# Two-layer graph network: normalised neighbour sums, then gated messages with a GRU

A Trainium2 kernel in raw Bass, and a series of changes to it. Each change is traced through the code, then its result is given.

In each of `NB` steps, as many as there are blocks of 128 nodes, gpsimd gathers `TPB` source-row tiles, the vector engine builds `select` masks, and the tensor engine sums the selected rows into a PSUM window that `add_sums` adds into `agg`. In layer 0 the first `RAW` steps gather raw rows of `x` and normalise them on the vector and scalar engines; during these steps the same engines also normalise `x` chunk by chunk into `h0_table`, from which the later `table_step` calls gather finished rows. Each layer-0 step i from 2 on also runs the node work of block i - 2: convolution, residual, normalisation, projection, and the `keep_ad` write that replaces that block of `adx`. Layer 1 gathers messages from `msg_table`, gates them, applies a GRU and a batch normalisation, and stores the output. Semaphores with running counts order the engines, and two parities of many buffers alternate.

## The inputs

The reference program's inputs, by name, type and shape:

~~~text
x: float32 [12500, 128]
src: int32 [212500]
dst: int32 [212500]
L0_gnn_w_s: float32 [128, 128]
L0_gnn_w_n: float32 [128, 128]
L1_gnn_W_msg: float32 [128, 128]
L1_gnn_b_msg: float32 [128]
L1_gnn_W_att: float32 [256, 1]
L1_gnn_b_att: float32 [1]
L1_gnn_W_ih: float32 [384, 128]
L1_gnn_b_ih: float32 [384]
L1_gnn_W_hh: float32 [384, 128]
L1_gnn_b_hh: float32 [384]
L1_gnn_gamma: float32 [128]
L1_gnn_beta: float32 [128]
~~~

## The kernel

This version passes the check below. Parts that the changes do not touch are left out, as marked.

~~~python
from contextlib import ExitStack
import concourse.bass as bass
from concourse import mybir
P = 128
D = 128
TPB = 17
STRIDE = 8
MARGIN = 64
ROW1 = 144
LN_EPS = 1e-5
BN_EPS = 1e-5
OFF = float(1 << 20)
GROUPS = ((0, 4), (4, 8), (8, 12), (12, TPB))
STEP_EDGES = TPB * P
ALU = mybir.AluOpType
ACT = mybir.ActivationFunctionType
AX = mybir.AxisListType
F32 = mybir.dt.float32
I32 = mybir.dt.int32
def pairs(eng, count, body, last_apart=False):
    turns = count // 2
    end = turns - 1 if last_apart and turns > 1 else turns
    body(0, 0, True)
    body(1, 1, True)
    if end > 1:
        with eng.Fori(1, end, 1) as turn:
            body(turn * 2, 0, False)
            body(turn * 2 + 1, 1, False)
    if end < turns:
        body(count - 2, 0, False)
        body(count - 1, 1, False)
def gnn_program(nc, x, src, dst, w_s, w_n, w_msg, b_msg, w_att, b_att, w_ih, b_ih, w_hh, b_hh,
                gamma, beta, out):
    N = x.shape[0]
    E = src.shape[0]
    NB = -(-N // P)
    assert NB % 2 == 0 and -(-E // STEP_EDGES) == NB and STRIDE * TPB >= P
    TAIL = N - (NB - 1) * P
    EFULL = E // STEP_EDGES
    ETAIL = E - EFULL * STEP_EDGES
    COLS = MARGIN + NB * P + MARGIN
    LB = 7 if NB % 14 == 0 else NB // 2
    NCH = NB // LB
    TILES = NB * TPB
    TURNS = -(-TPB // 4)
    WIN = STRIDE * (TPB - 1) + P
    PAD0 = EFULL // 32 * 32
    SLOTS = [(j0 + (j0 > 0), j1 + 1) for j0, j1 in GROUPS]
    EDGE_DMAS = ((PAD0 > 0) + EFULL - PAD0 + (ETAIL > 0))
    RAW = min(4 + NCH, NB)
    h0_table = nc.dram_tensor("h0_table", [NB * P, D], F32, kind="Internal").ap()
    msg_table = nc.dram_tensor("msg_table", [NB * P, ROW1], F32, kind="Internal").ap()
    x1_rows = nc.dram_tensor("x1_rows", [NB * P, D], F32, kind="Internal").ap()
    h1t_blocks = nc.dram_tensor("h1t_blocks", [NB, D, P], F32, kind="Internal").ap()
    ctx = ExitStack()
    with ctx:
        def sb(name, shape, dt=F32):
            return ctx.enter_context(nc.sbuf_tensor(name, shape, dt))
        def sem(name):
            return ctx.enter_context(nc.semaphore(name))
        agg = sb("agg", [P, COLS])
        adx = sb("adx", [P, COLS])
        srcT = sb("srcT", [P, NB + 2, TPB], I32)
        dstT = sb("dstT", [P, NB, TPB])
        idx = sb("idx", [P, 2, TPB], I32)
        rows = sb("rows", [P, 2, TPB, ROW1])
        win = sb("win", [P, TPB, P])
        select = sb("select", [P, 2, TPB, P])
        gate = sb("gate", [P, TPB, P])
        ident = sb("ident", [P, P])
        ones = sb("ones", [P, P])
# ... lines 72 to 118 left out
        STAGED = 4 * STEP_EDGES
# ... lines 120 to 127 left out
        ps = ctx.enter_context(nc.psum_tensor("ps", [P, 8, 512], F32))
# ... lines 129 to 138 left out
        def block_cols(k, w=P):
            return bass.ds(k * P + MARGIN, w)
# ... lines 141 to 204 left out
        n0_h1T = sem("n0_h1T")
        n0_proj = sem("n0_proj")
        n0_msg = sem("n0_msg")
        n0_ad = sem("n0_ad")
        n1_gates = sem("n1_gates")
        n1_rz = sem("n1_rz")
        n1_rh = sem("n1_rh")
        n1_pre = sem("n1_pre")
        n1_cand = sem("n1_cand")
        n1_diff = sem("n1_diff")
        n1_zd = sem("n1_zd")
        n1_hnew = sem("n1_hnew")
        n1_bst = sem("n1_bst")
        bn_dve = sem("bn_dve")
        bn_std = sem("bn_std")
        y_scaled = sem("y_scaled")
        y_turned = sem("y_turned")
        y_added = sem("y_added")
        def adx_chunk(c, b):
            return adx[:, bass.ds(c * (LB * D) + (MARGIN + b * D), D)]
        def raw_and_table_steps(eng, raw_step, table_step):
            pairs(eng, NCH + 2, raw_step)
            for i in range(NCH + 2, RAW):
                raw_step(i, i % 2, False, False)
            if RAW < NB:
                with eng.Fori(RAW // 2, NB // 2, 1) as turn:
                    table_step(turn * 2, 0)
                    table_step(turn * 2 + 1, 1)
        block = ctx.enter_context(nc.Block())
        @block.sync
        def _(sp):
            for to, of, landed in ((e_src_i, src, src_in), (e_dst_i, dst, dst_in)):
                if PAD0:
                    sp.dma_start(to[0:PAD0, :], of[0:PAD0 * STEP_EDGES].rearrange(
                        "(p n) -> p n", n=STEP_EDGES)).then_inc(landed, 16)
                sp.wait_ge(pads_set, 1)
                for q in range(PAD0, EFULL + (ETAIL > 0)):
                    n = STEP_EDGES if q < EFULL else ETAIL
                    sp.dma_start(to[q:q + 1, 0:n], of[q * STEP_EDGES:q * STEP_EDGES + n].rearrange(
                        "(p n) -> p n", p=1)).then_inc(landed, 16)
            for c in range(NCH):
                full = LB if c < NCH - 1 else LB - 1
                if full:
                    sp.dma_start(
                        adx[:, MARGIN + c * LB * D:MARGIN + (c * LB + full) * D].rearrange(
                            "p (b f) -> p b f", f=D),
                        x[c * LB * P:(c * LB + full) * P, :].rearrange("(b p) f -> p b f", p=P),
                    ).then_inc(x_in, 16)
            sp.dma_start(adx[0:TAIL, MARGIN + (NB - 1) * D:MARGIN + NB * D],
                         x[(NB - 1) * P:N, :]).then_inc(x_in, 16)
            for to, of in ((weight_s[:], w_s), (weight_n[:], w_n), (weight_m[:, 0:D], w_msg),
                           (weight_m[:, D:D + 1], w_att[0:D, :]), (att_d[:], w_att[D:2 * D, :]),
                           (w_in[:, 0:3, :], w_ih.rearrange("(g p) d -> p g d", p=P)),
                           (w_in[:, 3:6, :], w_hh.rearrange("(g p) d -> p g d", p=P)),
                           (b_row[:, 0:D], b_msg.rearrange("(a d) -> a d", a=1)),
                           (b_row[:, D:D + 1], b_att.rearrange("(a d) -> a d", a=1)),
                           (b_cols[:, 0:3], b_ih.rearrange("(g p) -> p g", p=P)),
                           (b_cols[:, 3:6], b_hh.rearrange("(g p) -> p g", p=P)),
                           (b_cols[:, 6:7], gamma.rearrange("(p a) -> p a", a=1)),
                           (b_cols[:, 7:8], beta.rearrange("(p a) -> p a", a=1))):
                sp.dma_start(to, of, allow_slow_non_contiguous=True).then_inc(weights_in, 16)
            def nodes0(k, par, table=False):
                sp.wait_ge(n0_x1, k + 1)
                sp.dma_start(x1_rows[bass.ds(k * P, P), :], x1b[:, par]).then_inc(x1_out[par], 16)
                sp.wait_ge(n0_h1T, k + 1)
                sp.dma_start(h1t_blocks[bass.ds(k, 1)].rearrange("a f n -> f (a n)"),
                             h1T[:, par]).then_inc(h1t_out[par], 16)
                sp.wait_ge(n0_msg, k + 1)
                sp.dma_start(msg_table[bass.ds(k * P, P), :], msgb[:, par]).then_inc(msg_out[par], 16)
                if table:
                    sp.wait_ge(chunk_normed, k + 1)
                    sp.dma_start(h0_table[bass.ds(k * (LB * P), LB * P), :].rearrange(
                        "(b p) f -> p b f", p=P), h0s[:, par]).then_inc(h0_out[par], 16)
            with sp.Fori(0, NCH // 2, 1) as turn:
                nodes0(turn * 2, 0, True)
                nodes0(turn * 2 + 1, 1, True)
            with sp.Fori(NCH // 2, NB // 2, 1) as turn:
                nodes0(turn * 2, 0)
                nodes0(turn * 2 + 1, 1)
            for c in range(2):
                sp.wait_ge(x1_out[c], 16 * (NB // 2))
                sp.wait_ge(h1t_out[c], 16 * (NB // 2))
            def load_h1(k, par):
                sp.dma_start(h1T[:, par], h1t_blocks[bass.ds(k, 1)].rearrange("a f n -> f (a n)")
                             ).then_inc(h1t_in[par], 16)
            load_h1(0, 0)
            load_h1(1, 1)
            def nodes1(k, par, first):
                last = isinstance(k, int) and k >= NB - 2
                if not last:
                    sp.wait_ge(n1_diff, k + 1)
                    load_h1(k + 2, par)
                sp.wait_ge(att_ready[-1], NB if last else k + 2)
                sp.dma_start(adx[:, block_cols(k)], x1_rows[bass.ds(k * P, P), :]).then_inc(x1_in[par], 16)
            pairs(sp, NB, nodes1, last_apart=True)
            def store_y(c, par, first):
                sp.wait_ge(y_added, c + 1)
                last = isinstance(c, int) and c == NCH - 1
                full = LB - 1 if last else LB
                if full:
                    sp.dma_start(out[bass.ds(c * (LB * P), full * P), :].rearrange("(b p) f -> p b f", p=P),
                                 out_s[:, par, 0:full, :]).then_inc(y_out[par], 16)
                if last:
                    sp.dma_start(out[(NB - 1) * P:N, :], out_s[0:TAIL, par, LB - 1, :]
                                 ).then_inc(y_out[par], 16)
            pairs(sp, NCH, store_y, last_apart=True)
            sp.wait_ge(y_out[0], 16 * (NCH // 2))
            sp.wait_ge(y_out[1], 16 * (NCH // 2 + (1 if LB > 1 else 0)))
        @block.gpsimd
        def _(pool):
# ... lines 315 to 324 left out
            def gathers(layer, i, par, table, width):
                pool.wait_ge(idx_ready, i + (layer * NB + 1)).then_inc(own_waits, 1)
                for j in range(TPB):
                    pool.indirect_dma_start(
                        out=rows[:, par, j, 0:width], out_offset=None, in_=table,
                        in_offset=bass.IndirectOffsetOnAxis(ap=idx[:, par, j:j + 1], axis=0)
                    ).then_inc(gathered[par * TPB + j], 16)
            def general(layer, table, width):
                with pool.If(bad):
                    with pool.Fori(0, TILES, 1) as t:
                        pool.wait_ge(gen_idx, t + (layer * TILES + 1)).then_inc(own_waits, 1)
                        pool.indirect_dma_start(
                            out=gen_row[:, 0:width], out_offset=None, in_=table,
                            in_offset=bass.IndirectOffsetOnAxis(ap=gen_src[:, 0:1], axis=0)
                        ).then_inc(gen_gathered, 16)
                    pool.nop()
# ... lines 341 to 344 left out
            general(0, x, D)
            with pool.Fori(1, RAW // 2, 1) as turn:
                gathers(0, turn * 2, 0, x, D)
                gathers(0, turn * 2 + 1, 1, x, D)
            if RAW < NB:
                for c in range(2):
                    pool.wait_ge(h0_out[c], 16 * (NCH // 2))
                with pool.Fori(RAW // 2, NB // 2, 1) as turn:
                    gathers(0, turn * 2, 0, h0_table, D)
                    gathers(0, turn * 2 + 1, 1, h0_table, D)
            for c in range(2):
                pool.wait_ge(msg_out[c], 16 * (NB // 2))
            general(1, msg_table, ROW1)
            with pool.Fori(0, NB // 2, 1) as turn:
                gathers(1, turn * 2, 0, msg_table, ROW1)
                gathers(1, turn * 2 + 1, 1, msg_table, ROW1)
        @block.scalar
        def _(act):
            act.wait_ge(flag_ready, 1)
            bad = act.value_load(bad_i[0:1, 0:1], min_val=0, max_val=1)
            act.wait_ge(weights_ready, 1)
            with act.If(bad):
                with act.Fori(0, TILES, 1) as n:
                    act.wait_ge(gen_ln_dve, n * 4 + 2)
                    nc.scalar.activation(gen_ln[:, 8:9], gen_ln[:, 7:8], ACT.Sqrt, bias=eps[:, 0:1]
# ... lines 370 to 373 left out
                act.nop()
            def root(i, g, own_only=False):
                a, b = (0, 1) if own_only else SLOTS[g]
                act.wait_ge(var_ready[g], i + 1)
                nc.scalar.activation(row_std[:, a:b], row_mv[:, a:b, 1], ACT.Sqrt, bias=eps[:, 0:1]
                                     ).then_inc(std_ready[g], 1)
            def norm(i, par, g, own_only=False):
                act.wait_ge(shift_ready[g], i + 1)
                if g == 0:
                    last = nc.scalar.activation(h0b[:, par], adx[:, block_cols(i)], ACT.Relu,
                                                bias=row_shift[:, 0:1], scale=row_rstd[:, 0:1])
                if not own_only:
                    for j in range(*GROUPS[g]):
                        last = nc.scalar.activation(rows[:, par, j, 0:D], rows[:, par, j, 0:D], ACT.Relu,
                                                    bias=row_shift[:, j + 1:j + 2],
                                                    scale=row_rstd[:, j + 1:j + 2])
                last.then_inc(rows_normed[g], 1)
            def keep_h0(i, par):
                act.wait_ge(n0_turned, i + 1)
                nc.scalar.copy(h0T[:, par], ps_t[:, 0:P]).then_inc(n0_h0T, 1)
            def chunk_root(c):
                act.wait_ge(chunk_var, c + 1)
                nc.scalar.activation(chunk_sc[:, 0], chunk_mv[:, :, 1], ACT.Sqrt, bias=eps[:, 0:1]
                                     ).then_inc(chunk_std, 1)
            def chunk_norm(c, par):
                act.wait_ge(chunk_shift, c + 1)
                if not (isinstance(c, int) and c < 2):
                    act.wait_ge(h0_out[par], (c - par) * 8)
                for b in range(LB):
                    last = nc.scalar.activation(
                        h0s[:, par, b, :], adx_chunk(c, b), ACT.Relu,
                        bias=chunk_sc[:, 2, b:b + 1], scale=chunk_sc[:, 1, b:b + 1])
                last.then_inc(chunk_normed, 1)
            def keep_sums(k, par):
                act.wait_ge(sums_added[0], NB if isinstance(k, int) and k == NB - 1 else k + 2)
                nc.scalar.copy(aggs[:, par], agg[:, block_cols(k)]).then_inc(n0_agg, 1)
            def std0(k, par):
                act.wait_ge(n0_var, k + 1)
                nc.scalar.activation(nst[:, par, 8:9], nst[:, par, 7:8], ACT.Sqrt, bias=eps[:, 0:1]
                                     ).then_inc(n0_std, 1)
            def keep_h1(k, par):
                act.wait_ge(n0_hT, k + 1)
                if not (isinstance(k, int) and k < 2):
                    act.wait_ge(h1t_out[par], (k - par) * 8)
                nc.scalar.activation(h1T[:, par], ps_h, ACT.Relu).then_inc(n0_h1T, 1)
            def keep_ad(k, par):
                act.wait_ge(n0_proj, k + 1)
                nc.scalar.activation(adx[:, block_cols(k)], ps_a, ACT.Identity,
                                     bias=b_all[:, D:D + 1]).then_inc(n0_ad, 1)
            def raw_step(i, par, first, build=True):
                if not first:
                    keep_sums(i - 2, par)
                root(i, 0)
                root(i, 1)
                norm(i, par, 0)
                root(i, 2)
                norm(i, par, 1)
                if build and not first:
                    chunk_root(i - 2)
                root(i, 3)
                if not first:
                    std0(i - 2, par)
                norm(i, par, 2)
                if not first:
                    keep_h1(i - 2, par)
                norm(i, par, 3)
                if build and not first:
                    chunk_norm(i - 2, par)
                    act.wait_ge(chunk_normed, i - 1)
                if not first:
                    keep_ad(i - 2, par)
                keep_h0(i, par)
            def table_step(i, par):
                keep_sums(i - 2, par)
                root(i, 0, True)
                norm(i, par, 0, True)
                std0(i - 2, par)
                keep_h0(i, par)
                keep_h1(i - 2, par)
                keep_ad(i - 2, par)
            raw_and_table_steps(act, raw_step, table_step)
            for stage in (keep_sums, std0, keep_h1, keep_ad):
                stage(NB - 2, 0)
                stage(NB - 1, 1)
            act.wait_ge(n0_ad, NB)
            with act.If(bad):
                with act.Fori(0, TILES, 1) as t:
                    act.wait_ge(gen_gathered, t * 16 + 16 * (TILES + 1))
                    with act.Fori(0, NB, 1) as k:
                        act.wait_ge(gen_add, t * NB + (k + TILES * NB))
                        nc.scalar.activation(gate[:, 0], adx[:, block_cols(k)], ACT.Sigmoid,
# ... lines 465 to 467 left out
            def gates1(k, par):
                act.wait_ge(n1_gates, k + 1)
                nc.scalar.activation(rz[:, par, 0], ps_g1[par][:, 0:P], ACT.Sigmoid, bias=b_rz[:, 0:1])
                nc.scalar.activation(rz[:, par, 1], ps_g1[par][:, P:2 * P], ACT.Sigmoid, bias=b_rz[:, 1:2]
                                     ).then_inc(n1_rz, 1)
            def cand1(k, par):
                act.wait_ge(n1_pre, k + 1)
                nc.scalar.activation(tmp[:, par, 2], tmp[:, par, 1], ACT.Tanh, bias=b_cols[:, 2:3]
                                     ).then_inc(n1_cand, 1)
            def step1(i, par, first):
                for g, (j0, j1) in enumerate(GROUPS):
                    if g == 0 and not (isinstance(i, int) and i == 0):
                        act.wait_ge(att_ready[-1], i)
                    for j in range(j0, j1):
# ... lines 482 to 485 left out
                    last.then_inc(gate_ready[g], 1)
                    if not first and g == 1:
                        gates1(i - 2, par)
                    if not first and g == 2:
                        cand1(i - 2, par)
            pairs(act, NB, step1)
            for stage in (gates1, cand1):
                stage(NB - 2, 0)
# ... lines 494 to 497 left out
            def scale(c, par, first):
                if not first:
                    act.wait_ge(y_turned, c - 1)
                nc.scalar.activation(y_s[:, par], agg[:, bass.ds(c * (LB * P) + MARGIN, LB * P)].rearrange(
                    "p (b n) -> p b n", n=P), ACT.Identity, bias=bn[:, 5:6], scale=bn[:, 4:5]
                ).then_inc(y_scaled, 1)
            pairs(act, NCH, scale)
        @block.vector
        def _(dve):
# ... lines 507 to 526 left out
            def turned_tiles():
                for q in range(0, TPB, 4):
                    n = turned[0]
                    turned[0] += 1
                    dve.wait_ge(edges_turned, n + 1)
                    yield q, min(4, TPB - q), ps[:, n % 2, :].rearrange("p (j s) -> p j s", s=P)
            for q, m, got in turned_tiles():
                v.tensor_copy(srcT[:, 0:NB, q:q + m].rearrange("p s j -> p j s"), got[:, 0:m, 0:NB]
# ... lines 535 to 549 left out
            v.tensor_reduce(flags[0:NB, 0:1], in_window, AX.X, ALU.max)
            v.tensor_reduce(flags[0:NB, 1:2], in_window, AX.X, ALU.min).then_inc(setup_dve, 1)
            dve.wait_ge(setup_dve, 5)
            v.tensor_scalar(flags[0:NB, 2:3], flags[0:NB, 0:1], float(P - MARGIN - 1), None, ALU.is_gt)
# ... lines 554 to 558 left out
            dve.wait_ge(flag_sum, 1)
            v.tensor_scalar(flags[:, 5:6], ps_w[:, 0:1], 1.0, None, ALU.min).then_inc(setup_dve, 1)
            dve.wait_ge(setup_dve, 8)
            v.tensor_copy(bad_i[:], flags[0:1, 5:6])
# ... lines 563 to 620 left out
            def add_sums(layer, i, par, first):
                dve.wait_ge(sums_ready[layer], i + 1)
                if not (isinstance(i, int) and i == 0):
                    dve.wait_ge(sums_added[layer], i)
                to = agg[:, bass.ds(i * P, WIN)]
                v.tensor_tensor(to, to, ps_agg[:, par], ALU.add).then_inc(sums_added[layer], 1)
            def next_indices(i, par):
                v.tensor_copy(idx[:, par, :], srcT[:, bass.ds(i + 2, 1), :].rearrange("p s j -> p (s j)")
                              ).then_inc(idx_ready, 1)
            def stats(i, par, g, own_only=False):
                a, b = (0, 1) if own_only else SLOTS[g]
                if g == 0:
                    last = v.bn_stats(row_stats[:, 0, :], adx[:, block_cols(i)])
                if not own_only:
                    for j in range(*GROUPS[g]):
                        dve.wait_ge(gathered[par * TPB + j], (i - par) * 8 + 16)
                        last = v.bn_stats(row_stats[:, j + 1, :], rows[:, par, j, 0:D])
                last.then_inc(stats_done[g], 1)
                dve.wait_ge(stats_done[g], i + 1).then_inc(own_waits, 1)
                for slot in range(a, b):
                    last = v.bn_aggr(row_mv[:, slot, :], row_stats[:, slot, :])
                last.then_inc(var_ready[g], 1)
            def shifts(i, g, own_only=False):
                a, b = (0, 1) if own_only else SLOTS[g]
                dve.wait_ge(std_ready[g], i + 1)
                v.reciprocal(row_rstd[:, a:b], row_std[:, a:b]).then_inc(rstd_ready[g], 1)
                dve.wait_ge(rstd_ready[g], i + 1)
                v.scalar_tensor_tensor(out=row_shift[:, a:b], in0=row_mv[:, a:b, 0], scalar=-1.0,
                                       in1=row_rstd[:, a:b], op0=ALU.mult, op1=ALU.mult
                                       ).then_inc(shift_ready[g], 1)
            def chunk_stat(c):
                if not (isinstance(c, int) and c == 0):
                    dve.wait_ge(chunk_normed, c)
                for b in range(LB):
                    last = v.bn_stats(chunk_stats[:, b, :], adx_chunk(c, b))
                last.then_inc(chunk_stats_done, 1)
                dve.wait_ge(chunk_stats_done, c + 1).then_inc(own_waits, 1)
                for b in range(LB):
                    last = v.bn_aggr(chunk_mv[:, b, :], chunk_stats[:, b, :])
                last.then_inc(chunk_var, 1)
            def chunk_shifts(c):
                dve.wait_ge(chunk_std, c + 1)
                v.reciprocal(chunk_sc[:, 1], chunk_sc[:, 0]).then_inc(chunk_rstd, 1)
                dve.wait_ge(chunk_rstd, c + 1)
                v.scalar_tensor_tensor(out=chunk_sc[:, 2], in0=chunk_mv[:, :, 0], scalar=-1.0,
                                       in1=chunk_sc[:, 1], op0=ALU.mult, op1=ALU.mult
                                       ).then_inc(chunk_shift, 1)
            def residual0(k, par):
                dve.wait_ge(n0_conv, k + 1)
                if not (isinstance(k, int) and k < 2):
                    dve.wait_ge(x1_out[par], (k - par) * 8)
                v.scalar_tensor_tensor(out=x1b[:, par], in0=ps_c[:, 0:D], scalar=0.0,
                                       in1=adx[:, block_cols(k)], op0=ALU.max, op1=ALU.add
                                       ).then_inc(n0_x1, 1)
                v.tensor_copy(agg[:, block_cols(k)], zeros[:])
                dve.wait_ge(n0_x1, k + 1)
                v.bn_stats(nst[:, par, 0:6], x1b[:, par]).then_inc(n0_stats, 1)
                dve.wait_ge(n0_stats, k + 1).then_inc(own_waits, 1)
                v.bn_aggr(nst[:, par, 6:8], nst[:, par, 0:6]).then_inc(n0_var, 1)
            def norm0(k, par):
                dve.wait_ge(n0_std, k + 1)
                v.reciprocal(nst[:, par, 9:10], nst[:, par, 8:9]).then_inc(n0_rstd, 1)
                dve.wait_ge(n0_rstd, k + 1)
                v.tensor_scalar(hnb[:, par], x1b[:, par], nst[:, par, 6:7], nst[:, par, 9:10],
                                ALU.subtract, ALU.mult).then_inc(n0_norm, 1)
            def message0(k, par):
                dve.wait_ge(n0_proj, k + 1)
                if not (isinstance(k, int) and k < 2):
                    dve.wait_ge(msg_out[par], (k - par) * 8)
                v.tensor_tensor(msgb[:, par, 0:D + 1], ps_m[:, 0:D + 1], b_msg_all[:], ALU.add
                                ).then_inc(n0_msg, 1)
            def select_windows(i, par):
                v.tensor_tensor(select[:, par], dstT[:, bass.ds(i, 1), :].rearrange("p s j -> p (s j)")
                                .unsqueeze(2).to_broadcast([P, TPB, P]), win[:], ALU.is_equal
                                ).then_inc(sel_ready, 1)
            def raw_step(i, par, first, build=True):
                stats(i, par, 0)
                select_windows(i, par)
                stats(i, par, 1)
                shifts(i, 0)
                if not first:
                    residual0(i - 2, par)
                stats(i, par, 2)
                shifts(i, 1)
                if build and not first:
                    chunk_stat(i - 2)
                stats(i, par, 3)
                if not first:
                    norm0(i - 2, par)
                shifts(i, 2)
                shifts(i, 3)
                if build and not first:
                    chunk_shifts(i - 2)
                if not first:
                    message0(i - 2, par)
                add_sums(0, i, par, first)
                next_indices(i, par)
            def table_step(i, par):
                stats(i, par, 0, True)
                select_windows(i, par)
                shifts(i, 0, True)
                residual0(i - 2, par)
                norm0(i - 2, par)
                message0(i - 2, par)
                add_sums(0, i, par, False)
                next_indices(i, par)
            dve.wait_ge(x_in, 16 * (NCH + (LB > 1)))
            general(0)
            raw_and_table_steps(dve, raw_step, table_step)
            for stage in (residual0, norm0, message0):
                stage(NB - 2, 0)
                stage(NB - 1, 1)
            def mix1(k, par):
                dve.wait_ge(n1_rz, k + 1)
                v.scalar_tensor_tensor(out=tmp[:, par, 0], in0=ps_g1[par][:, 2 * P:3 * P],
                                       scalar=b_cols[:, 5:6], in1=rz[:, par, 0], op0=ALU.add, op1=ALU.mult
                                       ).then_inc(n1_rh, 1)
                dve.wait_ge(n1_rh, k + 1)
                v.tensor_tensor(tmp[:, par, 1], tmp[:, par, 0], ps_g1[par][:, 3 * P:4 * P], ALU.add
                                ).then_inc(n1_pre, 1)
            def update1(k, par, width=P):
                dve.wait_ge(n1_cand, k + 1)
                v.tensor_tensor(tmp[:, par, 3], h1T[:, par], tmp[:, par, 2], ALU.subtract
                                ).then_inc(n1_diff, 1)
                dve.wait_ge(n1_diff, k + 1)
                v.tensor_tensor(tmp[:, par, 0], tmp[:, par, 3], rz[:, par, 1], ALU.mult).then_inc(n1_zd, 1)
                dve.wait_ge(n1_zd, k + 1)
                v.tensor_tensor(agg[:, block_cols(k)], tmp[:, par, 2], tmp[:, par, 0], ALU.add
                                ).then_inc(n1_hnew, 1)
                dve.wait_ge(n1_hnew, k + 1)
                v.bn_stats(bst[:, bass.ds(k, 1), :].rearrange("p s c -> p (s c)"),
                           agg[:, block_cols(k, width)]).then_inc(n1_bst, 1)
            def step1(i, par, first):
                for g, (j0, j1) in enumerate(GROUPS):
# ... lines 755 to 759 left out
                    last.then_inc(att_ready[g], 1)
                    if not first and g == 1:
                        mix1(i - 2, par)
                    if not first and g == 2:
                        update1(i - 2, par)
                add_sums(1, i, par, first)
                if not (isinstance(i, int) and i >= NB - 2):
                    next_indices(i, par)
            general(1)
            pairs(dve, NB, step1, last_apart=True)
            mix1(NB - 2, 0)
            mix1(NB - 1, 1)
# ... lines 772 to 786 left out
            def residual(c, par, first):
                dve.wait_ge(y_turned, c + 1)
                if not first:
                    dve.wait_ge(y_out[par], (c - par) * 8)
                v.tensor_tensor(out_s[:, par].rearrange("p b f -> p (b f)"), ps_y[par],
                                adx[:, bass.ds(c * (LB * D) + MARGIN, LB * D)], ALU.add).then_inc(y_added, 1)
            pairs(dve, NCH, residual)
        @block.tensor
        def _(pe):
            t = nc.tensor
            def turn_edges(of, n0):
                for n in range(n0, n0 + TURNS):
                    if n >= 2:
                        pe.wait_ge(edges_kept, n - 1)
                    for j in range((n - n0) * 4, min(TPB, (n - n0) * 4 + 4)):
                        last = t.transpose(ps[:, n % 2, j % 4 * P:j % 4 * P + NB],
                                           of[0:NB, j * P:(j + 1) * P], ident[0:NB, 0:NB])
                    last.then_inc(edges_turned, 1)
            pe.wait_ge(setup_dve, 2)
            turn_edges(e_src, 0)
            pe.wait_ge(setup_dve, 7)
            t.matmul(ps_w[:, 0:1], lhsT=ones[0:NB, :], rhs=flags[0:NB, 4:5], start=True, stop=True
                     ).then_inc(flag_sum, 1)
            turn_edges(e_dst, TURNS)
# ... lines 811 to 814 left out
            last.then_inc(weights_turned, 1)
            t.matmul(ps_m[:, 0:D + 1], lhsT=ones[0:1, :], rhs=b_row[:], start=True, stop=True
                     ).then_inc(biases_spread, 1)
            pe.wait_ge(flag_ready, 1)
            bad = pe.value_load(bad_i[0:1, 0:1], min_val=0, max_val=1)
            pe.wait_ge(weights_ready, 1)
            def general(layer):
                with pe.If(bad):
                    with pe.Fori(0, TILES, 1) as n:
                        if layer == 0:
                            pe.wait_ge(gen_normed, n + 1).then_inc(own_waits, 1)
                        else:
                            pe.wait_ge(gen_gathered, n * 16 + 16 * (TILES + 1)).then_inc(own_waits, 1)
                        with pe.Fori(0, NB, 1) as k:
                            pe.wait_ge(gen_sel, n * NB + (k + (layer * TILES * NB + 1)))
                            t.matmul(ps_g, lhsT=gen_row[:, 0:D], rhs=select[:, 0, 0], start=True, stop=True
                                     ).then_inc(gen_mm, 1)
                    pe.nop()
            def sums(layer, i, par, j):
                return t.matmul(ps_agg[:, par, STRIDE * j:STRIDE * j + P], lhsT=rows[:, par, j, 0:D],
                                rhs=select[:, par, j], start=(j == 0), stop=(j == TPB - 1),
                                skip_group_check=True)
            def free_sums(layer, i):
                if not (isinstance(i, int) and i < 2):
                    pe.wait_ge(sums_added[layer], i - 1)
                elif layer == 1:
                    pe.wait_ge(sums_added[0], NB)
            def turn_h0(k, par):
                pe.wait_ge(rows_normed[0], k + 1)
                if not (isinstance(k, int) and k == 0):
                    pe.wait_ge(n0_h0T, k)
                t.transpose(ps_t[:, 0:P], h0b[:, par], ident[:]).then_inc(n0_turned, 1)
            def conv(k, par):
                pe.wait_ge(n0_h0T, k + 1)
                pe.wait_ge(n0_agg, k + 1)
                if not (isinstance(k, int) and k == 0):
                    pe.wait_ge(n0_x1, k)
                t.matmul(ps_c[:, 0:D], lhsT=h0T[:, par], rhs=weight_s[:], start=True, stop=False)
                t.matmul(ps_c[:, 0:D], lhsT=aggs[:, par], rhs=weight_n[:], start=False, stop=True
                         ).then_inc(n0_conv, 1)
            def turn_norm(k, par):
                pe.wait_ge(n0_norm, k + 1)
                if not (isinstance(k, int) and k == 0):
                    pe.wait_ge(n0_h1T, k)
                t.transpose(ps_h, hnb[:, par], ident[:]).then_inc(n0_hT, 1)
            def project(k, par):
                pe.wait_ge(n0_h1T, k + 1)
                if not (isinstance(k, int) and k == 0):
                    pe.wait_ge(n0_msg, k)
                    pe.wait_ge(n0_ad, k)
                t.matmul(ps_m[:, 0:D + 1], lhsT=h1T[:, par], rhs=weight_m[:], start=True, stop=True)
                t.matmul(ps_a, lhsT=att_d_all[:], rhs=h1T[:, par], start=True, stop=True
                         ).then_inc(n0_proj, 1)
            def raw_step(i, par, first, build=True):
                free_sums(0, i)
                if not first:
                    conv(i - 2, par)
                pe.wait_ge(sel_ready, i + 1)
                for g, (j0, j1) in enumerate(GROUPS):
                    pe.wait_ge(rows_normed[g], i + 1)
                    for j in range(j0, j1):
                        last = sums(0, i, par, j)
                    if not first and g == 1:
                        turn_norm(i - 2, par)
                    if not first and g == 2:
                        project(i - 2, par)
                last.then_inc(sums_ready[0], 1)
                turn_h0(i, par)
            def table_step(i, par):
                free_sums(0, i)
                conv(i - 2, par)
                pe.wait_ge(sel_ready, i + 1)
                for j in range(TPB):
                    pe.wait_ge(gathered[par * TPB + j], (i - par) * 8 + 16)
                    last = sums(0, i, par, j)
                    if j == 2:
                        turn_h0(i, par)
                    if j == 7:
                        turn_norm(i - 2, par)
                    if j == 11:
                        project(i - 2, par)
                last.then_inc(sums_ready[0], 1)
            general(0)
            raw_and_table_steps(pe, raw_step, table_step)
            for stage in (conv, turn_norm, project):
                stage(NB - 2, 0)
                stage(NB - 1, 1)
            def gates(k, par):
                pe.wait_ge(sums_added[1], NB if isinstance(k, int) and k == NB - 1 else k + 2)
                pe.wait_ge(h1t_in[par], (k - par) * 8 + 16)
                block = agg[:, block_cols(k)]
                for g in range(2):
                    t.matmul(ps_g1[par][:, g * P:(g + 1) * P], lhsT=w_gates[:, g], rhs=block, start=True, stop=False)
                    t.matmul(ps_g1[par][:, g * P:(g + 1) * P], lhsT=w_gates[:, 3 + g], rhs=h1T[:, par],
                             start=False, stop=True)
                t.matmul(ps_g1[par][:, 2 * P:3 * P], lhsT=w_gates[:, 5], rhs=h1T[:, par], start=True, stop=True)
                t.matmul(ps_g1[par][:, 3 * P:4 * P], lhsT=w_gates[:, 2], rhs=block, start=True, stop=True
                         ).then_inc(n1_gates, 1)
            def step1(i, par, first):
                free_sums(1, i)
                for g, (j0, j1) in enumerate(GROUPS):
                    pe.wait_ge(att_ready[g], i + 1)
                    for j in range(j0, j1):
                        last = sums(1, i, par, j)
                    if not first and g == 0:
                        gates(i - 2, par)
                last.then_inc(sums_ready[1], 1)
            general(1)
            pairs(pe, NB, step1)
            gates(NB - 2, 0)
            gates(NB - 1, 1)
            def turn_y(c, par, first):
                pe.wait_ge(y_scaled, c + 1)
                if not first:
                    pe.wait_ge(y_added, c - 1)
                for b in range(LB):
                    last = t.transpose(ps_y[par][:, b * P:(b + 1) * P], y_s[:, par, b, :], ident[:])
                last.then_inc(y_turned, 1)
            pairs(pe, NCH, turn_y)
_INS = ["x", "src", "dst", "L0_gnn_w_s", "L0_gnn_w_n", "L1_gnn_W_msg", "L1_gnn_b_msg", "L1_gnn_W_att",
        "L1_gnn_b_att", "L1_gnn_W_ih", "L1_gnn_b_ih", "L1_gnn_W_hh", "L1_gnn_b_hh", "L1_gnn_gamma",
        "L1_gnn_beta"]
def kernel(**inputs):
    import numpy as np
    import concourse.bacc as bacc
    from concourse.bass_utils import run_bass_kernel_spmd
    nc = bacc.Bacc("TRN2", target_bir_lowering=False, num_devices=1)
    arrays, args = {}, []
    for name in _INS:
        a = np.ascontiguousarray(inputs[name])
        arrays[f"in_{name}"] = a
        args.append(nc.dram_tensor(f"in_{name}", a.shape, mybir.dt.from_np(a.dtype), kind="ExternalInput").ap())
    shape = arrays["in_x"].shape
    out = nc.dram_tensor("out_0", shape, F32, kind="ExternalOutput").ap()
# ... lines 949 to 952 left out
~~~

## The check

Each version is built for the chip and then run in the instruction-level simulator with its race detector on. The run must end, and the outputs must be finite and agree with the reference within bounds. A version can fail by a data race (a PSUM bank conflict among them), a semaphore race, a deadlock, NaN or inf, wrong values, a read of memory that it has not written, or a refusal by the build. The simulator fills memory that was never written with NaN and refuses most reads of bytes that still belong to an earlier tile.

## Change 1, to the kernel above

~~~diff
--- before.py
+++ after.py
@@ -47,7 +47,7 @@
     PAD0 = EFULL // 32 * 32
     SLOTS = [(j0 + (j0 > 0), j1 + 1) for j0, j1 in GROUPS]
     EDGE_DMAS = ((PAD0 > 0) + EFULL - PAD0 + (ETAIL > 0))
-    RAW = min(4 + NCH, NB)
+    RAW = min(2 + NCH, NB)
     h0_table = nc.dram_tensor("h0_table", [NB * P, D], F32, kind="Internal").ap()
     msg_table = nc.dram_tensor("msg_table", [NB * P, ROW1], F32, kind="Internal").ap()
     x1_rows = nc.dram_tensor("x1_rows", [NB * P, D], F32, kind="Internal").ap()
@@ -223,9 +223,7 @@
         def adx_chunk(c, b):
             return adx[:, bass.ds(c * (LB * D) + (MARGIN + b * D), D)]
         def raw_and_table_steps(eng, raw_step, table_step):
-            pairs(eng, NCH + 2, raw_step)
-            for i in range(NCH + 2, RAW):
-                raw_step(i, i % 2, False, False)
+            pairs(eng, RAW, raw_step)
             if RAW < NB:
                 with eng.Fori(RAW // 2, NB // 2, 1) as turn:
                     table_step(turn * 2, 0)
@@ -275,10 +273,10 @@
                     sp.wait_ge(chunk_normed, k + 1)
                     sp.dma_start(h0_table[bass.ds(k * (LB * P), LB * P), :].rearrange(
                         "(b p) f -> p b f", p=P), h0s[:, par]).then_inc(h0_out[par], 16)
-            with sp.Fori(0, NCH // 2, 1) as turn:
+            with sp.Fori(0, (RAW - 2) // 2, 1) as turn:
                 nodes0(turn * 2, 0, True)
                 nodes0(turn * 2 + 1, 1, True)
-            with sp.Fori(NCH // 2, NB // 2, 1) as turn:
+            with sp.Fori((RAW - 2) // 2, NB // 2, 1) as turn:
                 nodes0(turn * 2, 0)
                 nodes0(turn * 2 + 1, 1)
             for c in range(2):
@@ -420,7 +418,7 @@
                 act.wait_ge(n0_proj, k + 1)
                 nc.scalar.activation(adx[:, block_cols(k)], ps_a, ACT.Identity,
                                      bias=b_all[:, D:D + 1]).then_inc(n0_ad, 1)
-            def raw_step(i, par, first, build=True):
+            def raw_step(i, par, first):
                 if not first:
                     keep_sums(i - 2, par)
                 root(i, 0)
@@ -428,7 +426,7 @@
                 norm(i, par, 0)
                 root(i, 2)
                 norm(i, par, 1)
-                if build and not first:
+                if not first:
                     chunk_root(i - 2)
                 root(i, 3)
                 if not first:
@@ -437,10 +435,9 @@
                 if not first:
                     keep_h1(i - 2, par)
                 norm(i, par, 3)
-                if build and not first:
+                if not first:
                     chunk_norm(i - 2, par)
                     act.wait_ge(chunk_normed, i - 1)
-                if not first:
                     keep_ad(i - 2, par)
                 keep_h0(i, par)
             def table_step(i, par):
@@ -693,7 +690,7 @@
                 v.tensor_tensor(select[:, par], dstT[:, bass.ds(i, 1), :].rearrange("p s j -> p (s j)")
                                 .unsqueeze(2).to_broadcast([P, TPB, P]), win[:], ALU.is_equal
                                 ).then_inc(sel_ready, 1)
-            def raw_step(i, par, first, build=True):
+            def raw_step(i, par, first):
                 stats(i, par, 0)
                 select_windows(i, par)
                 stats(i, par, 1)
@@ -702,16 +699,15 @@
                     residual0(i - 2, par)
                 stats(i, par, 2)
                 shifts(i, 1)
-                if build and not first:
+                if not first:
                     chunk_stat(i - 2)
                 stats(i, par, 3)
                 if not first:
                     norm0(i - 2, par)
                 shifts(i, 2)
                 shifts(i, 3)
-                if build and not first:
+                if not first:
                     chunk_shifts(i - 2)
-                if not first:
                     message0(i - 2, par)
                 add_sums(0, i, par, first)
                 next_indices(i, par)
@@ -865,7 +861,7 @@
                 t.matmul(ps_m[:, 0:D + 1], lhsT=h1T[:, par], rhs=weight_m[:], start=True, stop=True)
                 t.matmul(ps_a, lhsT=att_d_all[:], rhs=h1T[:, par], start=True, stop=True
                          ).then_inc(n0_proj, 1)
-            def raw_step(i, par, first, build=True):
+            def raw_step(i, par, first):
                 free_sums(0, i)
                 if not first:
                     conv(i - 2, par)
~~~

The change lowers RAW to min(2 + NCH, NB), runs all raw steps through one pairs call, drops the build flag, and bounds the sync engine's table-storing loop by (RAW - 2) // 2. Two things are to be checked: whether each h0_out semaphore reaches the 16 * (NCH // 2) that gpsimd awaits before reading h0_table, and whether every adx chunk is normed before keep_ad overwrites any of its blocks.

`NCH` is even: it is `NB / 7` when `NB` is a multiple of 14, and 2 otherwise. For `NB` of 4 or more, `RAW` is therefore `NCH + 2`, and `(RAW - 2) // 2` is `NCH // 2`. The table loop issues `NCH` stores of alternating parity, 16 each, so both `h0_out` semaphores reach `16 * (NCH // 2)`. The last store needs raw step `NCH + 1`, whose rows gpsimd gathers from `x` ahead of its wait.

`chunk_norm(i - 2)` reads chunk i - 2 of `adx`, and `keep_ad(i - 2)` writes block i - 2. Block k lies in chunk `k // LB`, with `LB` at least 2. For k above 0 that chunk belongs to an earlier step; for k = 0 it is chunk 0 of the same step.

Between the two calls stands `act.wait_ge(chunk_normed, i - 1)`, and chunks 0 to i - 2 give exactly i - 1 increments. The increment sits on the chunk's last activation, and the Trainium skill's page "PSUM — Partial Sum Buffer" states that the ScalarE queue is strict FIFO and that such increments fire on completion. Every chunk is read before its blocks change.

Verdict: it passes the check.

Result: the version passed the check.

## Change 2, to the kernel above

~~~diff
--- before.py
+++ after.py
@@ -47,7 +47,7 @@
     PAD0 = EFULL // 32 * 32
     SLOTS = [(j0 + (j0 > 0), j1 + 1) for j0, j1 in GROUPS]
     EDGE_DMAS = ((PAD0 > 0) + EFULL - PAD0 + (ETAIL > 0))
-    RAW = min(4 + NCH, NB)
+    RAW = min(2 + NCH, NB)
     h0_table = nc.dram_tensor("h0_table", [NB * P, D], F32, kind="Internal").ap()
     msg_table = nc.dram_tensor("msg_table", [NB * P, ROW1], F32, kind="Internal").ap()
     x1_rows = nc.dram_tensor("x1_rows", [NB * P, D], F32, kind="Internal").ap()
~~~

The change lowers RAW from min(4 + NCH, NB) to min(2 + NCH, NB) and leaves every loop that uses it as written. Two things are to be checked: whether pairs over NCH + 2 and range(NCH + 2, RAW) together run exactly RAW raw steps on each engine, and whether all h0_table stores can finish without depending on gathers that gpsimd holds behind h0_out.

`NCH` is even, being `NB / 7` for `NB` a multiple of 14 and 2 otherwise, so for `NB` of 4 or more `RAW` is now `NCH + 2`. `pairs(eng, NCH + 2, raw_step)` runs steps 0 to `NCH + 1`, and `range(NCH + 2, RAW)` is empty. The scalar, vector and tensor engines each run `RAW` raw steps and, when `NB` exceeds `RAW`, take up `table_step` at step `RAW`, where gpsimd's table gathers also start.

Storing chunk k makes sync wait for `n0_x1`, `n0_h1T`, `n0_msg` and `chunk_normed` at k + 1. Step k + 2 raises all four, because `residual0`, `keep_h1`, `message0` and `chunk_norm` are called there with i - 2. Chunk `NCH - 1` therefore needs raw step `NCH + 1`, which is `RAW - 1`.

The rows of that step come from `x` through `pool.Fori(1, RAW // 2, 1)`, ahead of the wait on `h0_out`, and its indices were written by `next_indices` at step `NCH - 1`. No raw step waits for a gather from `h0_table`, so each `h0_out` climbs to `16 * (NCH // 2)` and gpsimd goes on.

Verdict: it passes the check.

Result: the version passed the check.

## Change 3, to the kernel above

~~~diff
--- before.py
+++ after.py
@@ -428,7 +428,7 @@
                 norm(i, par, 0)
                 root(i, 2)
                 norm(i, par, 1)
-                if build and not first:
+                if not first:
                     chunk_root(i - 2)
                 root(i, 3)
                 if not first:
~~~

The change makes the scalar engine's raw_step call chunk_root(i - 2) on every step but the first pair, whatever build is. Two things are to be checked: whether chunk_var reaches i - 1 on every step where chunk_root now waits for it, and whether each chunk_root write of chunk_sc[:, 0] and increment of chunk_std is matched by a chunk_shifts on the vector engine.

`chunk_root(c)` begins with `act.wait_ge(chunk_var, c + 1)`. `chunk_var` is raised once per `chunk_stat`, which the vector engine calls only under `if build and not first:`. `pairs` runs steps 0 to `NCH + 1` with `build` True, so `chunk_stat` covers chunks 0 to `NCH - 1` and the count stops at `NCH`. `RAW` is `NCH + 4` for every even `NB` from 6 up, so the plain loop adds steps `NCH + 2` and `NCH + 3` with `build` False. In the first of these the scalar engine calls `chunk_root(NCH)` and waits for `NCH + 1`, which nothing supplies.

That wait precedes the write of `chunk_sc[:, 0]`, so the `chunk_std` increment that no `chunk_shifts` would match is never reached.

Behind the wait stands `std0(NCH)`. The vector engine passes `stats(i, par, 3)` and stops in `norm0(NCH)`, waiting for `n0_std` at `NCH + 1`. The tensor engine stops in `turn_norm(NCH)` on `n0_norm`, sync stops on `n0_h1T`, and gpsimd stops on the `idx_ready` that `next_indices` would raise, or on `msg_out` if `NB` equals `RAW`. Every engine is parked, and the kernel deadlocks.

Verdict: it deadlocks.

Result: the version deadlocked.

~~~text
DeadlockException: Deadlock detected!
simulate(): machine quiescent with 18 timeline(s) still parked — deadlock:
  core 0 I-1207: parked on SemWait { wait: SyncWait { sync_type: semaphore, id: 188, ant_name: Some("chunk_var"), wait_mode: sem_ge_imm, wait_value: Some(15), wait_reg: None }, receive_overhead_ns: 8 }
  core 0 I-1209: parked on DeviceAcquire { device: Engine { engine: Activation, component: WAIT_STAGE }, role: OTHER, parts: DeviceParts { mask: 65535, mode: 0 } }
  core 0 I-1211: parked on DeviceAcquire { device: Engine { engine: Activation, component: WAIT_STAGE }, role: OTHER, parts: DeviceParts { mask: 65535, mode: 0 } }
  core 0 I-1213: parked on DeviceAcquire { device: Engine { engine: Activation, component: WAIT_STAGE }, role: OTHER, parts: DeviceParts { mask: 65535, mode: 0 } }
[cut]
~~~
